# A change to a kernel

A Trainium2 kernel in raw Bass. Each change is traced through the code before it is run; then its result is given, and at the end why.

## The inputs

From the reference program:

~~~python
kernel_name = 'mk_flamingo_gated_d1_seqx_r4_7e499d'
~~~

The reference program's inputs, by name, type and shape:

~~~text
x: float32 [16, 128, 512]
ctx_2048: float32 [16, 128, 512]
g_xattn: float32 [1]
g_ffn: float32 [1]
L0_xattn_gamma: float32 []
L0_ffn_down_w: float32 [512, 256]
L0_ffn_down_b: float32 [256]
L0_ffn_up_w: float32 [256, 512]
L0_ffn_up_b: float32 [512]
L0_ffn_router_w: float32 [512, 8]
L0_ffn_router_b: float32 [8]
L0_ffn_shared_w1: float32 [256, 256]
L0_ffn_shared_b1: float32 [256]
L0_ffn_shared_w2: float32 [256, 256]
L0_ffn_shared_b2: float32 [256]
L0_ffn_core_w: float32 [512, 512]
L0_ffn_core_b: float32 [512]
L0_ffn_e0_w1: float32 [256, 256]
L0_ffn_e0_b1: float32 [256]
L0_ffn_e0_w2: float32 [256, 256]
L0_ffn_e0_b2: float32 [256]
L0_ffn_e1_w1: float32 [256, 512]
L0_ffn_e1_b1: float32 [512]
L0_ffn_e1_w2: float32 [512, 256]
L0_ffn_e1_b2: float32 [256]
L0_ffn_e2_w1: float32 [256, 768]
L0_ffn_e2_b1: float32 [768]
L0_ffn_e2_w2: float32 [768, 256]
L0_ffn_e2_b2: float32 [256]
L0_ffn_e3_w1: float32 [256, 1024]
L0_ffn_e3_b1: float32 [1024]
L0_ffn_e3_w2: float32 [1024, 256]
L0_ffn_e3_b2: float32 [256]
L0_ffn_e4_w1: float32 [256, 256]
L0_ffn_e4_b1: float32 [256]
L0_ffn_e4_w2: float32 [256, 256]
L0_ffn_e4_b2: float32 [256]
L0_ffn_e5_w1: float32 [256, 512]
L0_ffn_e5_b1: float32 [512]
L0_ffn_e5_w2: float32 [512, 256]
L0_ffn_e5_b2: float32 [256]
L0_ffn_e6_w1: float32 [256, 768]
L0_ffn_e6_b1: float32 [768]
L0_ffn_e6_w2: float32 [768, 256]
L0_ffn_e6_b2: float32 [256]
L0_ffn_e7_w1: float32 [256, 1024]
L0_ffn_e7_b1: float32 [1024]
L0_ffn_e7_w2: float32 [1024, 256]
L0_ffn_e7_b2: float32 [256]
~~~

## The kernel

This version passes the check below. Parts that the changes do not touch are left out, as marked.

~~~python
from contextlib import ExitStack
import numpy as np
import concourse.bass as bass
from concourse import mybir
F32 = mybir.dt.float32
F16 = mybir.dt.float16
U32 = mybir.dt.uint32
I32 = mybir.dt.int32
ALU = mybir.AluOpType
ACT = mybir.ActivationFunctionType
AX = mybir.AxisListType
P = 128
B, D, L = 16, 128, 512
NH, DH = 8, 16
QUADS = NH // 2
LB = L // P
SCALE = DH ** -0.5
EPS = 1e-5
HID = [256, 512, 768, 1024, 256, 512, 768, 1024]
E = len(HID)
LAT = 256
NT = sum(HID) // P
COST_LAMBDA = 1e-7
TILES = [h // P for h in HID] + [LAT // P]
FIRST = [sum(TILES[:e]) for e in range(E + 1)]
NTS = sum(TILES)
C_W1 = 0
C_W2 = C_W1 + NTS * LAT
C_DOWN = C_W2 + NTS * LAT
C_CORE = C_DOWN + LB * LAT
C_UP = C_CORE + LB * L
NCOL = C_UP + 2 * L
WCH = NCOL // B
PARTS = 3
K_QK = PARTS * DH
R_MAX = K_QK
HALF = 64
K_ID, K_M1, K_M2, K_ME, K_MO, K_PH, K_IOTA, K_COST, K_E = 0, 128, 256, 384, 385, 386, 388, 396, 428
NCONST = 460
G4 = 4
NG = B // G4
BLK = 256
ROWS = B * D
REGION = ROWS + BLK
DUMP = E * REGION
HALVES = [1 if t <= 4 else 2 for t in TILES[:E]]
HBASE = [sum(HALVES[:e]) for e in range(E)]
NJ = (2 * ROWS // BLK + E - 1) * 2 - HALVES.count(1)
# ... lines 49 to 51 left out
META = 16
ROW = 2 * LAT + 2 * META
class Tally:
    def __init__(self, sem, step=1):
        self.sem, self.step, self.value, self.at = sem, step, 0, {}
    def plan(self, *key, n=1):
        self.value += self.step * n
        self.at[key] = self.value
class Clock:
    def __init__(self, eng, period, setup, apart=False):
        self.eng, self.turn, self.period, self.setup = eng, None, period, setup
        self.apart = apart
    def wait(self, tally, *key, apart=False):
        if key not in tally.at:
            assert self.turn is None and key[0] < 0
            return
        v = tally.at[key]
        if self.turn is not None:
            later = (key[0] + self.period,) + key[1:]
            v = v + self.turn * (tally.at[later] - v)
            if apart or self.apart:
                v = self.eng.to_reg(v)
                self.eng.wait_ge(self.setup.sem, self.setup.value)
        self.eng.wait_ge(tally.sem, v)
    def index(self, n):
        return n if self.turn is None else n + self.turn * self.period
# ... lines 78 to 96 left out
def half_columns(b1):
    cols = []
    for e in range(E):
        for s in range(HALVES[e]):
            both = np.zeros((P, 8), np.float32)
            n = min(4, TILES[e] - 4 * s)
            both[:, :n] = b1[e][:, 4 * s:4 * s + n]
            both[:, 4:4 + n] = 1
            cols.append(both)
    return cols
def constants():
# ... lines 108 to 117 left out
    c[:, K_COST:K_COST + 4 * E] = np.tile(np.float32(COST_LAMBDA) * np.array([2 * LAT * h for h in HID], np.float32), 4)
# ... lines 119 to 130 left out
def program(nc, x, ctx_kv, gx, gf, gamma, wall, bcol, b2, rw, rb, upb, coreb, const, ones, out):
    x1s = nc.dram_tensor("x1_rows", [B, P, L], F32, kind="Internal").ap()
    us = nc.dram_tensor("u_rows", [B, P, L], F32, kind="Internal").ap()
    sq = nc.dram_tensor("q_scratch", [B, P, PARTS, L], F16, kind="Internal").ap()
    sk = nc.dram_tensor("k_scratch", [B, P, PARTS, L], F16, kind="Internal").ap()
    sd = nc.dram_tensor("den_scratch", [B, 2, NH, L], F32, kind="Internal").ap()
    with ExitStack() as whole:
        ps = lambda n, s, c: c.enter_context(nc.psum_tensor(n, s, F32))
        sb = lambda n, s, d=F32, c=whole: c.enter_context(nc.sbuf_tensor(n, s, d))
        sem = lambda n: whole.enter_context(nc.semaphore(n))
# ... lines 141 to 153 left out
            def both(name):
                def run(eng):
                    tail, rest = parts_b[name](eng)
                    parts_a[name](eng, tail)
                    rest()
                return run
# ... lines 160 to 164 left out
def attention(nc, c, keep, sb, ps, sem, x, ctx_kv, gx, gf, gamma, wall, const, ones, x1s, us, sq, sk, sd):
    cst, whi, wlo, gate = keep["cst"], keep["whi"], keep["wlo"], keep["gate"]
    ident = cst[:, K_ID:K_ID + P]
    A = lambda n, s, d=F32: sb(n, s, d, c)
# ... lines 169 to 172 left out
    def stacks(i):
        if i:
            A("gap", [P, 3, L])
        own = [A(f"{n}{i}", [P, 2, QUADS // 2, L], F16) for n in ("QS", "KS")]
        return own + [A(f"VT{i}", [P, LB, 2, QUADS, 32])]
# ... lines 178 to 182 left out
    QS, KS, VT = zip(*pair)
# ... lines 184 to 188 left out
    U = [A(f"U{g}", [P, L]) for g in range(2)]
# ... lines 190 to 197 left out
    ring = [ps(f"ring{i}", [P, L], c) for i in range(3)]
    pv = ps("pv", [P, L], c)
    T = lambda n, step=1: Tally(sem(n), step)
    t_cst, t_gates, t_one, t_vt, t_gate = T("a_cst", 16), T("a_gates", 16), T("a_ones", 16), T("a_vt"), T("a_gate")
# ... lines 202 to 209 left out
    t_max, t_dve, t_pool = T("dve_max"), T("dve_small"), T("pool")
    t_cst.plan("all")
    STEPS, BEHIND = 8, 7
# ... lines 213 to 233 left out
    WINDOWS = range(B + 2)
# ... lines 235 to 249 left out
    def dve_small(w):
        return ([(w + 1, "stats"), (w + 1, "aggr")] if w + 1 < B else []) + \
               ([(w - 2, "recip")] if 2 <= w < B else []) + \
               ([(w - 3, "xstats"), (w - 3, "xaggr")] if w >= 3 else []) + \
               ([(w - 2, "recip")] if B <= w < B + 2 else [])
# ... lines 255 to 293 left out
    def over_windows(eng, body, tail, apart=False):
        ck = Clock(eng, 2, t_cst, apart)
        for w in range(-1, 4):
            body(ck, w)
        with eng.Fori(0, (B - 6) // 2) as turn:
            ck.turn = turn
            body(ck, 4)
            body(ck, 5)
        ck.turn = None
        for w in range(B - 2, B + 2):
            tail.get(w, lambda: None)()
            body(ck, w)
    late = {}
    def sync(sp, tail):
        def stack(ck, b, g, side):
            scr, dst, stored = ((sq, QS[b % 2], t_sq), (sk, KS[b % 2], t_sk))[side]
            ck.wait(stored, b)
            ck.wait(t_ring, b - 2, "st", 4 * g + 3, 3)
            for a in range(2):
                src = scr[ck.index(b)].rearrange("(n a g d) r q -> g a (d r) n q", a=2, g=2, d=DH)[g, a]
                sp.dma_start(dst[HALF * a:HALF * a + K_QK, g, :, :], src).then_inc(t_stk[g][b % 2].sem, 16)
        def row_of_ones(i):
            for a in range(2):
                r = HALF * a + R_MAX
                sp.dma_start(KS[i][r:r + 1, :, :, :].rearrange("o g n q -> o (g n q)"), ones[:, 0:QUADS * L]).then_inc(t_one.sem, 16)
        def load_x(ck, b):
            ck.wait(t_pool, b - 2, "qf")
            sp.dma_start(xt[b % 2], x[ck.index(b)]).then_inc(t_x[b % 2].sem, 16)
        def load_ctx(ck, b):
            ck.wait(t_pool, b - 2, "kl")
            ck.wait(t_ring, b - 2, "vt", 1)
            sp.dma_start(ct[b % 2], ctx_kv[ck.index(b)]).then_inc(t_c[b % 2].sem, 16)
        def load_weights(ck, n):
            ck.wait(t_pool, n - 2, "wlo")
            sp.dma_start(wst[n % 2], wall[:, bass.ds(ck.index(n) * WCH, WCH)]).then_inc(t_wl[n % 2].sem, 16)
# ... lines 329 to 395 left out
        def last_x1():
            sp.wait_ge(t_pool.sem, t_pool.at[B - 1, "x1"])
            sp.dma_start(x1s[B - 1], ao[(B - 1) % 2][:, :]).then_inc(t_st.sem, 16)
        def last_u():
            sp.wait_ge(t_pool.sem, t_pool.at[B - 1, "u"])
            sp.dma_start(us[B - 1], un[:, :]).then_inc(t_us.sem, 16)
        late["sync"] = last_x1, last_u
        over_windows(sp, body, tail, apart=True)
    def tensor(pe, tail):
        pe.wait_ge(t_cst.sem, 16)
        def ring_free(ck, key):
            n = place[key] - 3
            if n >= 0:
                ck.wait(t_use, *ring_keys[n])
        def body(ck, w):
            if w < 0:
                return
            for kind, b, *rest in pe_jobs(w):
# ... lines 414 to 424 left out
                elif kind == "st":
                    s, j = rest
                    g, lb = s // 4, s % 4
                    if lb == 0 and j == 0:
                        ck.wait(t_m[g], b)
                        if b == 0 and g == 0:
                            pe.wait_ge(t_one.sem, 16 * 4)
                    key = (b, "st", s, j)
                    ring_free(ck, key)
# ... lines 434 to 452 left out
                elif kind == "m":
# ... lines 454 to 456 left out
                    ring_free(ck, key)
                    pe.transpose(ring[place[key] % 3][0:16, 0:P], mx[:, g, :, :].rearrange("p a k -> p (a k)"), ident).then_inc(t_ring.sem, 1)
                else:
                    a, = rest
# ... lines 461 to 469 left out
    def scalar(act, tail):
# ... lines 471 to 474 left out
        def max_row(ck, b, g):
            ck.wait(t_use, b, "m", g)
            act.dma_start(QS[b % 2][R_MAX:P:HALF, g, :, :].rearrange("a n q -> a (n q)"), mrow[g][:, :]).then_inc(t_m[g].sem, 16)
        def value_sums(ck, b, s):
            ck.wait(t_pv, b, s)
            ck.wait(t_pool, b - 1, "nb")
            ck.wait(t_ds, b - 1)
            act.copy(U[s // 4][:, :], pv[:, :]).then_inc(t_ev.sem, 1)
        def body(ck, w):
            if w < 0:
# ... lines 485 to 529 left out
    def vector(dve, tail):
        PLACED = {1: ("stats",), 2: ("aggr",), 5: ("recip",), 6: ("xstats",), 7: ("xaggr",)}
# ... lines 532 to 564 left out
        def last_stats():
            for what in ("xstats", "xaggr"):
                small(Clock(dve, 2, t_cst), B - 1, what)
# ... lines 568 to 642 left out
        def body(ck, w):
            for k in pool_jobs(w):
                tail.get(k, lambda: None)()
                job(ck, *k)
            if w < 0:
                pool.wait_ge(t_gate.sem, 1)
                pool.tensor_tensor(gate[:, 5:6], gate[:, 3:4], gate[:, 2:3], ALU.mult).then_inc(t_gate.sem, 1)
                pool.wait_ge(t_gate.sem, 2)
                pool.tensor_scalar(cme[:, 0:2], cst[:, K_ME:K_ME + 2], gate[:, 5:6], None, ALU.mult).then_inc(t_gate.sem, 1)
                pool.wait_ge(t_gate.sem, 3)
        def last_norm():
            for what in ("xnegm", "xveps", "xrstd", "u"):
                job(Clock(pool, 2, t_cst), B - 1, what)
        late["gpsimd"] = last_norm
        over_windows(pool, body, tail, apart=True)
    def free_stacks(eng):
        eng.wait_ge(t_ring.sem, t_ring.at[B - 2, "st", 7, 3])
    def free_scores(eng):
        eng.wait_ge(t_ring.sem, t_ring.at[B - 1, "st", 7, 3])
    def free_early(eng):
        eng.wait_ge(t_ring.sem, t_ring.at[B - 2, "st", 7, 3])
        eng.wait_ge(t_pv.sem, t_pv.at[B - 2, 7])
        eng.wait_ge(t_sq.sem, t_sq.value)
        eng.wait_ge(t_sk.sem, t_sk.value)
    def free_products(eng):
        eng.wait_ge(t_pv.sem, t_pv.value)
        eng.wait_ge(t_use.sem, t_use.value)
        eng.wait_ge(t_ev.sem, t_ev.value)
    def free_hosts(eng):
        eng.wait_ge(t_pool.sem, t_pool.at[B - 2, "wlo"])
        eng.wait_ge(t_ring.sem, t_ring.at[B - 1, "vt", 1])
    def free_weights(eng):
        eng.wait_ge(t_pool.sem, t_pool.at[B - 1, "wlo"])
    def free_last(eng):
        eng.wait_ge(t_st.sem, t_st.value)
        eng.wait_ge(t_us.sem, t_us.value)
    def free_sums(eng):
        eng.wait_ge(t_pool.sem, t_pool.at[B - 1, "nb"])
        eng.wait_ge(t_ds.sem, t_ds.value)
    def free_merged(eng):
        eng.wait_ge(t_pool.sem, t_pool.at[B - 1, "att"])
    def stored(eng, b):
        eng.wait_ge(t_st.sem, t_st.at[b,])
        eng.wait_ge(t_us.sem, t_us.at[b,])
    def scores_read(eng):
        eng.wait_ge(t_max.sem, t_max.value)
# ... lines 689 to 691 left out
def ffn(nc, c, keep, sb, ps, sem, ends, x1s, us, bcol, b2, rw, rb, upb, coreb, const, out):
    cst, whi, wlo, gate = keep["cst"], keep["whi"], keep["wlo"], keep["gate"]
    ident = cst[:, K_ID:K_ID + P]
    A = lambda n, s, d=F32: sb(n, s, d, c)
    X, XA, u = keep["X"], keep["XA"], keep["u"]
    gsc = nc.dram_tensor("g_rows", [DUMP + BLK, ROW // 2], F32, kind="Internal").ap()
    ysum = nc.dram_tensor("y_sums", [2 * (ROWS + BLK), LAT], F32, kind="Internal").ap()
    by_token = ysum.rearrange("(t p s) c -> p t s c", p=P, s=2)
    xbs = nc.dram_tensor("xb_rows", [B, P, L], F32, kind="Internal").ap()
    uh, ul = A("uh", [P, LB, L], F16), A("ul", [P, LB, L], F16)
# ... lines 702 to 711 left out
    Ga, Gb = A("Ga", [P, G4, E]), A("Gb", [P, G4, E])
    cs2, tabs, GT = A("cst2", [P, NCONST2]), A("tabs", [P, 8 * sum(HALVES)]), A("GT", [32, L])
    lower, everyone = cs2[:, K2_LT:K2_LT + P], cs2[:, K2_ONE:K2_ONE + P]
    rk, pk, slf = A("rk", [P, G4, E]), A("pk", [P, 2, G4, E]), A("slf", [P, NG, 2, G4])
    slots, gat = A("slots", [P, NG, 2, G4], U32), A("gat", [P, NG, 2, G4])
    nf, nz, ni, nb = A("nf", [P, E]), A("nz", [P, E], I32), A("ni", [P, E], I32), A("nb", [P, E], I32)
    hc = A("hc", [P, 4, 16])
    ro, wo, bo, eo = (A(n, [P, NJ], I32) for n in ("ro", "wo", "bo", "eo"))
    bcur = A("bcur", [P, 2, 8])
    meta = [A(f"meta{i}", [P, 2, META]) for i in range(4)]
    gcur, to = A("gcur", [P, 4, 2]), A("to", [P, 2, 2], U32)
    tmp = [v[:, :, :].rearrange("p k q -> p (k q)") for v in (uh, ul)]
    wide_, wide2 = (v.bitcast(F32)[:, 0:NJ * E].rearrange("p (j e) -> p j e", e=E) for v in tmp)
    tr = tmp[0].bitcast(F32)[:, NJ * E:NJ * (E + 3)].rearrange("p (n j) -> p n j", n=3)
    ti = tmp[1].bitcast(I32)[:, NJ * E:NJ * (E + 6)].rearrange("p (n j) -> p n j", n=6)
    sah_of = lambda r, i: sah[i] if i or r else lp[:, :].bitcast(F16)[:, 0:L]
    row_of = lambda r, i: rows[i] if i < 2 or r else firsts[i - 2]
# ... lines 729 to 732 left out
    XB = A("XB", [P, G4, L])
    ysb = [A(f"ysb{i}", [P, 2, LAT]) for i in range(2)]
    acc = A("acc", [P, B, LAT])
# ... lines 736 to 745 left out
    zrow = zs[:, :]
    halves = [acc[:, 8 * i:8 * i + 8, :].rearrange("p (t s) c -> p t (s c)", s=2) for i in range(2)]
    blank = flat(u)[:, 0:ROW].rearrange("p (a c) -> p a c", a=2)
    xl = [uf[:, k, :] for k in range(LB)] + [gf_[:, 0, :], gf_[:, 1, :], flat(gh).bitcast(F32), flat(gl).bitcast(F32)]
    xl += [XA[:, k, :] for k in range(G4)]
    oh, ol = ([flat(v)[:, i * 1024:(i + 1) * 1024].rearrange("p (k q) -> p k q", k=2) for i in range(2)] for v in (uh, ul))
    Y = [ps(f"Y{i}", [P, G4, LAT], c) for i in range(2)]
    EH = [ps(f"EH{i}", [P, 2, L], c) for i in range(2)]
    H = [EH[i // 2][:, i % 2, :] for i in range(4)]
    N = [Y[i // 2][:, 2 * (i % 2):2 * (i % 2) + 2, :].rearrange("p t q -> p (t q)") for i in range(4)]
    RT = [Y[1][:, 2 * i:2 * i + 2, :].rearrange("p t q -> p (t q)").bitcast(F16) for i in range(2)]
    EY = [Y[1][:, 2 * i:2 * i + 2, :] for i in range(2)]
    T = lambda n, step=1: Tally(sem(n), step)
    t_in, t_xs = T("f_in", 16), T("f_xb_out", 16)
    t_xx, t_uu = ([T(f"{n}{i}", 16) for i in range(2)] for n in ("f_x", "f_u"))
    t_in.plan("all", n=6)
    t_in2 = T("f_in2", 16)
    t_in2.plan("all", n=2)
    t_pe, t_act, t_dve, t_pool = T("f_pe"), T("f_act"), T("f_dve"), T("f_pool")
    t_sc = [T(f"scatter_out{i}", 16) for i in range(G4)]
    t_zr = T("zero_rows", 16)
    t_gt = [T(f"block_in{i}", 16) for i in range(4)]
    t_mt = [T(f"meta_in{i}", 16) for i in range(4)]
    t_ad = [T(f"y_added{i}", 16) for i in range(2)]
    t_as, t_dz = T("sums_out", 16), T("dump_zero", 16)
    t_al = [T(f"sums_in{g}", 16) for g in range(NG)]
    t_xl = [T(f"xb_in{i}", 16) for i in range(12)]
    t_o = T("f_out", 16)
    R_ = lambda names: [("r", n) for n in names]
    route_a = [f"max{t}" for t in range(G4)] + [f"idx{t}" for t in range(G4)] + ["ef", "m1", "m2", "ms", "cs", "ca"]
    route_p = ["psum", "prcp", "q2", "p2s", "dz"]
    route_b = ["rk", "p1", "p2", "sl", "su"]
    route_c = ["e1", "g1", "g2", "G1", "G2", "Gi", "G"]
    tables = ["nf", "nz", "ni", "nb", "H", "c1", "c2", "c3", "ex", "dx", "A", "M1", "r1", "M2", "r2", "pki", "D", "valid",
              "e", "h", "t", "f", "b", "sub", "ro0", "ro1", "ro2", "ro", "wo0", "wo", "bo0", "bo"]
    four = lambda name: [(name, k) for k in range(4)]
    def seq(engine, r):
        cur = lambda ops: [(r, *o) for o in ops if r < NG]
        old = lambda ops: [(r - 1, *o) for o in ops if r > 0]
        if r == 0:
            return [(0, *o) for o in {
                "pe": four("uT") + [("lg", 0), ("lt", 0), ("h", 0), ("h", 1), ("rk", 0)] + four("rt") + [("a", 0), ("a", 1), ("gt", 0)],
# ... lines 788 to 808 left out
    ENGINES = (("pe", t_pe), ("act", t_act), ("dve", t_dve), ("pool", t_pool))
    BODIES = range(NG)
# ... lines 811 to 829 left out
    ring = []
    for o in [o for r in BODIES for o in seq("pe", r) if o not in early]:
        if o[1] in ("uT", "lg", "lt", "h", "a", "gt", "core", "rk", "tot"):
            ring.append(o)
    place = {o: n for n, o in enumerate(ring)}
    bank = lambda *o: N[early[o]] if o in early else H[place[o] % 4]
    t_ah, t_sum = T("f_high"), T("f_sum")
    for j in range(NJ):
        t_gt[j % 4].plan(j)
        t_mt[j % 4].plan(j)
        t_ad[j % 2].plan(j, n=2)
        for n in range(2):
# ... lines 842 to 844 left out
            if n == 0 and j >= 1:
                t_dve.plan("E", j - 1, "y")
    t_dve.plan("E", NJ - 1, "y")
    for j in range(NJ + 1):
        if j < NJ:
            for n in range(2):
                t_pe.plan("E", j, "h", n)
        if j >= 1:
            t_pe.plan("E", j - 1, "y")
    t_bc, t_gc, t_to = T("f_bcur"), T("f_gcur"), T("f_to")
    for j in range(NJ):
        for t_ in (t_bc, t_gc, t_to):
            t_.plan(j)
    for r in range(NG):
        t_as.plan(r)
    C_ORDER = list(range(12, 16)) + list(range(12))
    C_GROUPS = [C_ORDER[4 * g:4 * g + 4] for g in range(NG)]
    C_STEPS = [("ot", 0, (0, 1))]
    for g in range(NG):
        C_STEPS += [("fin", g, (0, 1))] + ([("ot", g + 1, (0, 1))] if g + 1 < NG else []) + [("fin", g, (2, 3))]
    for i in range(G4):
        t_pe.plan(NG - 1, "core", i)
        t_dve.plan(NG - 1, "core", i)
    for kind, g, ns in C_STEPS:
        if kind == "ot":
            t_al[g].plan("C", g, n=2)
            for n in range(2):
                (t_pool if g else t_sum).plan("C", g, "sum", n)
        for n in ns:
            t_pe.plan("C", g, kind, n)
            t_dve.plan("C", g, "ol" if kind == "ot" else "fin", n)
            if kind == "ot":
                t_act.plan("C", g, "oh", n)
            else:
                t_o.plan("C", g, n)
    turned = lambda g, n: Y[0][:, 2 * n:2 * n + 2, :].rearrange("p t q -> p (t q)")
    where = {t: (xl[n], n) for n, t in enumerate(C_ORDER[4:])}
    for n, t in enumerate(C_ORDER[4:]):
        t_xl[n].plan(t)
    def summands(g, n):
        one, two = (halves[g % 2][:, :, k * LAT + n * P:k * LAT + (n + 1) * P] for k in range(2))
        return one, one, two
    t_z, t_zd, t_zp = T("f_z"), T("f_zd"), T("f_zp")
    def wait(eng, tally, *key):
        tally, key = moved.get((tally, key), (tally, key))
        if key in tally.at:
            eng.wait_ge(tally.sem, tally.at[key])
        else:
            assert key[0] in (-1, NG) or key[0] == "C" and key[1] < 0, key
    def sync(sp):
        def load_u(r):
            ends["stored"](sp, (r + 1) * G4 - 1)
            if r in (1, 3):
                wait(sp, t_pe, (0, 0, 0, 1)[r], "uT", LB - 1)
            elif r == 2:
                sp.wait_ge(t_z.sem, 4)
            sp.dma_start(ub[r][:, :, :], us[r * G4:(r + 1) * G4].rearrange("t p q -> p t q")).then_inc(t_uu[r % 2].sem, 16)
        def load_x(r):
            ends["stored"](sp, (r + 1) * G4 - 1)
            if r == 1:
                ends["products"](sp)
                for i in (2, 3):
                    wait(sp, t_sc[i], 0, i)
            if r >= 2:
                wait(sp, t_xs, r - 2)
            sp.dma_start(xb[r][:, :, :], x1s[r * G4:(r + 1) * G4].rearrange("t p q -> p t q")).then_inc(t_xx[r % 2].sem, 16)
        def in_15():
            ends["hosts"](sp)
            load_u(0)
            load_x(0)
        def in_16():
            load_u(1)
        def before_17():
            ends["scores_done"](sp)
            sp.dma_start(cs2[:, :], const[:, NCONST:NCONST + NCONST2]).then_inc(t_in2.sem, 16)
            sp.dma_start(tabs[:, :], bcol[:, NTS + 2:NTS + 2 + 8 * sum(HALVES)]).then_inc(t_in2.sem, 16)
        def tables_in():
            for dst, src in ((bc[:, :], bcol[:, 0:NTS + 2]), (b2s[:, :], b2), (rws[:, :, :], rw), (tb[:, :], upb.partition_broadcast(P)),
                             (lp[:, :], coreb.partition_broadcast(P)),
                             (rbb[:, :, :], rb.unsqueeze(0).broadcast_to([G4, E]).partition_broadcast(P))):
                sp.dma_start(dst, src).then_inc(t_in.sem, 16)
        def rest():
# ... lines 927 to 931 left out
            def sums(r):
                wait(sp, t_act, r, "acc", 1)
                sp.dma_start(by_token[:, G4 * r:G4 * r + G4, 0, :], acc[:, G4 * r:G4 * r + G4, :]).then_inc(t_as.sem, 16)
            blocks = lambda d: d.rearrange("(a p) c -> p a c", p=P)
            def fillers():
                wait(sp, t_dve, NG - 1, "r", "nz")
                for e in range(E):
                    v = sp.value_load(nz[0:1, e:e + 1], min_val=e * REGION, max_val=e * REGION + ROWS)
                    sp.dma_start(blocks(gsc[bass.ds(v, BLK), :]), blank).then_inc(t_zr.sem, 16)
            for r in range(NG - 1):
# ... lines 942 to 946 left out
                if r == 1:
                    sp.wait_ge(t_zd.sem, 9)
                    zeros = lambda n: zrow.unsqueeze(1).broadcast_to([P, n, LAT])
                    sp.dma_start(by_token[:, B:B + 2, 0, :], zeros(2)).then_inc(t_dz.sem, 16)
                    sp.dma_start(by_token[:, :, 1, :], zeros(B + 2)).then_inc(t_dz.sem, 16)
                for t in range(G4):
                    if r == 0 and t == 1:
# ... lines 954 to 964 left out
            def load(j):
                at = sp.value_load(ro[0:1, j:j + 1], min_val=0, max_val=DUMP)
                if j >= 4:
                    wait(sp, t_pe, "E", j - 4, "h", 1)
                sp.dma_start_transpose(gT[j % 4], gsc[bass.ds(at, BLK), 0:LAT].bitcast(F16)).then_inc(t_gt[j % 4].sem, 16)
                if j >= 4:
                    sp.wait_ge(t_gc.sem, t_gc.at[j - 4,])
                    sp.wait_ge(t_to.sem, t_to.at[j - 4,])
                sp.dma_start(meta[j % 4][:, :, :], blocks(gsc[bass.ds(at, BLK), LAT:LAT + META])).then_inc(t_mt[j % 4].sem, 16)
# ... lines 974 to 979 left out
            xloads = C_ORDER[4:12]
            for j in range(NJ - 3):
                load(j + 3)
                if j >= 3 and j % 3 == 0 and xloads:
                    t = xloads.pop(0)
                    sp.dma_start(where[t][0], xbs[t]).then_inc(t_xl[where[t][1]].sem, 16)
            assert not xloads
            wait(sp, t_pe, "E", NJ - 1, "h", 1)
            for t in C_ORDER[12:]:
                sp.dma_start(where[t][0], xbs[t]).then_inc(t_xl[where[t][1]].sem, 16)
            def load_sums(g, s):
                r = C_GROUPS[g][0] // G4
                sp.dma_start(halves[g % 2][:, :, s * LAT:(s + 1) * LAT], by_token[:, G4 * r:G4 * r + G4, s, :]).then_inc(t_al[g].sem, 16)
            for s in range(2):
                sp.wait_ge(t_ad[s].sem, t_ad[s].value)
                load_sums(0, s)
                load_sums(1, s)
            for g in range(2, NG):
                wait(sp, t_pe, "C", g - 2, "ot", 1)
                load_sums(g, 0)
                load_sums(g, 1)
            for g in range(NG):
                for i, t in enumerate(C_GROUPS[g]):
                    wait(sp, t_dve, "C", g, "fin", i)
                    sp.dma_start(out[t], XB[:, t - 12, :] if t >= 12 else where[t][0]).then_inc(t_o.sem, 16)
            sp.wait_ge(t_o.sem, t_o.value)
        return {"tables": tables_in, (B - 1, "column"): in_15, (B, "loads"): in_16, B + 1: before_17}, rest
    def tensor(pe):
        def three(dst, wc, mh, ml, first, last, swap=False, skip=False):
            for n, (a, b) in enumerate(((whi, mh), (wlo, mh), (whi, ml))):
                l, r = (b, a[:, wc]) if swap else (a[:, wc], b)
                m = pe.matmul(dst, l, r, start=first and n == 0, stop=last and n == 2, skip_group_check=skip)
            return m
        def bias_products(lo, hi):
            for n in range(lo, hi, 4):
                for k, (g_, w_, q) in enumerate((g_, w_, q) for g_, w_ in ((gbh, whi), (gbl, whi), (gbh, wlo)) for q in range(4)):
                    wc = slice(C_W2 + (n + q) * LAT, C_W2 + (n + q + 1) * LAT)
                    m = pe.matmul(Y[0][32 * q:32 * q + 32, 0, :], g_[:, n + q, :], w_[:, wc],
                                  start=(n == 0 and k < 4), stop=(n == NT - 4 and k >= 8))
            return m
        def bank_free(o):
            if place[o] >= 4:
                read_out(*ring[place[o] - 4])
        def read_out(q, name, i):
            if True:
                if name == "lt":
                    wait(pe, t_dve, q, "r", "lred")
                elif name == "core":
                    wait(pe, t_dve, q, "core", i)
                elif name in ("rk", "tot"):
                    wait(pe, t_dve, q, "r", "rk" if name == "rk" else "nf")
                elif name == "uT":
                    wait(pe, t_act, q, "uh", i)
                else:
                    wait(pe, t_act, q, name, i)
        def do(r, name, i):
# ... lines 1036 to 1042 left out
            if name == "uT":
                if i == 0:
                    wait(pe, t_uu[r % 2], r)
                for t in range(G4):
                    m = pe.transpose(dst[:, t * P:t * P + P], ub[r][:, t, i * P:i * P + P], ident)
            elif name == "lg":
                for k in range(LB):
                    wait(pe, t_act, r, "uT", k)
                    m = pe.matmul(dst[32 * k:32 * k + 32, :], rws[:, k, :], uf[:, k, :], start=True, stop=True)
            elif name == "lt":
                wait(pe, t_act, r, "lg", 0)
                for t in range(G4):
                    m = pe.transpose(dst[:, t * P:t * P + P], lp[:, t * P:t * P + P], ident)
            elif name == "h":
                for k in range(LB):
# ... lines 1058 to 1070 left out
            elif name == "rt":
# ... lines 1072 to 1076 left out
                elif r >= 1:
                    wait(pe, t_act, r - 1, "row", i + 2)
                for n, g_ in enumerate((gh, gl)):
                    for k in range(2):
                        c0 = (2 * n + k) * P
# ... lines 1082 to 1117 left out
        def core(r, i, dst):
            for k in range(LB):
                if i == 0:
                    wait(pe, t_act, r, "guh", k)
                    wait(pe, t_dve, r, "gul", k)
                c0, cols = C_CORE + k * L, slice(i * P, i * P + P)
                m = three(dst, slice(c0, c0 + L), guh[:, k, cols], gul[:, k, cols], k == 0, k == LB - 1, swap=True)
            return m
# ... lines 1126 to 1158 left out
        def rows_0(lo, hi):
            if lo == 0:
                ends["scores"](pe)
            for k in range(lo, hi):
                do(0, "uT", k)
        def logits_0():
            pe.wait_ge(t_in.sem, t_in.value)
            do(0, "lg", 0)
        def rest():
# ... lines 1168 to 1171 left out
            for o in seq("pe", 0):
                if o in early:
                    continue
                if o[1] == "rk":
                    pe.wait_ge(t_in2.sem, t_in2.value)
# ... lines 1177 to 1185 left out
                    do(*o)
            wait(pe, t_dve, NG - 1, "r", "wo")
            at = {}
            for j in range(NJ + 1):
                if j < NJ:
                    at[j] = pe.value_load(wo[0:1, j:j + 1], min_val=0, max_val=(NT - 4) * LAT)
                    hidden(j, at[j])
                if j >= 1:
                    output(j - 1, at[j - 1])
            for n in range(2):
                wait(pe, t_act, "E", NJ - 1, n)
                wait(pe, t_act, "E", NJ - 2, n)
            for i in range(G4):
                core(NG - 1, i, H[i]).then_inc(t_pe.sem, 1)
            for kind, g, ns in C_STEPS:
                if kind == "ot":
                    for n in range(2):
                        wait(pe, t_pool if g else t_sum, "C", g, "sum", n)
                        if g >= 1:
                            wait(pe, t_dve, "C", g - 1, "ol", n)
                        for i in range(G4):
                            m = pe.transpose(turned(g, n)[:, i * P:i * P + P], halves[g % 2][:, i, n * P:n * P + P], ident)
                        m.then_inc(t_pe.sem, 1)
                    continue
                for i in ns:
                    if g >= 1:
                        wait(pe, t_dve, "C", g - 1, "fin", i)
                    else:
                        wait(pe, t_dve, NG - 1, "core", i)
                    for k in range(2):
                        if i == 0:
                            wait(pe, t_dve, "C", g, "ol", k)
                        c0, cols = C_UP + k * L, slice(i * P, i * P + P)
                        m = three(H[i], slice(c0, c0 + L), oh[g % 2][:, k, cols], ol[g % 2][:, k, cols], k == 0, k == 1, swap=True)
                    m.then_inc(t_pe.sem, 1)
        places = {(B - 1, "pv", 0): lambda: rows_0(0, 2), (B - 1, "pv", 1): lambda: rows_0(2, LB), (B - 1, "pv", 3): logits_0,
                  (B - 1, "pv", 5): lambda: do(0, "lt", 0), (B - 1, "pv", 6): lambda: do(0, "h", 0)}
        return places, rest
    def scalar(act):
        def do(r, name, i):
            if (r, name, i) in place or (r, name, i) in early:
                src = bank(r, name, i)
                wait(act, t_pe, r, name, i)
            if name == "uT":
                wait(act, t_act, r - 1, "guh", i)
                wait(act, t_dve, r - 1, "gul", i)
                m = act.copy(uf[:, i, :], src)
            elif name == "uh":
                wait(act, t_pe, r - 1, "h", 1)
                m = act.copy(uh[:, i, :], bank(r, "uT", i))
            elif name == "lg":
                wait(act, t_pe, r - 1, "lt", 0)
                m = act.copy(lp[:, :], src)
            elif name == "h":
                wait(act, t_pool, r - 1, "gh", i)
# ... lines 1241 to 1252 left out
            elif name == "guh":
                wait(act, t_act, r, "gu", i)
                wait(act, t_pe, r - 1, "core", G4 - 1)
                m = act.copy(guh[:, i, :], uf[:, i, :])
            elif name == "row":
                wait(act, t_pe, r, "rt", i)
                wait(act, t_sc[i], r - 1, i)
                if r == 1 and i == 2:
                    ends["last"](act)
                m = act.copy(row_of(r, i)[:, 0:2 * LAT], RT[i % 2][:, 0:2 * LAT])
            elif name == "pexp":
                wait(act, t_dve, r, "r", "lcl")
# ... lines 1265 to 1274 left out
            elif name == "gt":
                wait(act, t_pe, r - 1, "y", 1)
                m = act.copy(GT[:, :], src[0:32, :])
            elif name == "acc":
                wait(act, t_pe, r, "y", 1)
# ... lines 1280 to 1282 left out
                if r == 0 and i == 1:
                    ends["merged"](act)
                m = act.copy(acc[:, G4 * r + 2 * i:G4 * r + 2 * i + 2, :], Y[0][:, 2 * i:2 * i + 2, :])
            m.then_inc(t_act.sem, 1)
        def columns(j):
            v = act.value_load(bo[0:1, j:j + 1], min_val=0, max_val=8 * (sum(HALVES) - 1))
            if j >= 2:
                wait(act, t_act, "E", j - 2, 1)
            act.copy(bcur[:, j % 2, :], tabs[:, bass.ds(v, 8)]).then_inc(t_bc.sem, 1)
        def gates(j):
            v = act.value_load(eo[0:1, j:j + 1], min_val=0, max_val=E - 1)
            wait(act, t_mt[j % 4], j)
            if j >= 4:
                wait(act, t_dve, "E", j - 4, "y")
            act.copy(gcur[:, j % 4, :].unsqueeze(2), meta[j % 4][:, :, bass.ds(v, 1)]).then_inc(t_gc.sem, 1)
        def rest():
            do(0, "e2", 0)
            ends["products"](act)
            for r in BODIES:
                for o in seq("act", r):
                    if r == 0 and o[1] in ("pexp", "e2"):
                        continue
                    if o == (0, "a", 0):
                        ends["sums"](act)
                    do(*o)
                    if o == (0, "guh", 3):
                        act.wait_ge(t_z.sem, 4)
                        act.copy(zs[:, :], Y[0][:, 0, :]).then_inc(t_z.sem, 1)
                    elif o == (0, "a", 1):
                        act.wait_ge(t_z.sem, 6)
                        act.copy(Z[:, :], Y[0][:, 2, :]).then_inc(t_z.sem, 1)
            wait(act, t_dve, NG - 1, "r", "bo")
            act.wait_ge(t_in2.sem, t_in2.value)
            act.wait_ge(t_xs.sem, t_xs.value)
            columns(0)
            for j in range(NJ):
                for n in range(2):
                    wait(act, t_pe, "E", j, "h", n)
# ... lines 1321 to 1323 left out
                    wait(act, t_bc, j)
                    for s in range(2):
                        tile = 2 * n + s
                        m = act.activation(af[j % 2][:, tile, :], EH[j % 2][:, n, s * BLK:(s + 1) * BLK], ACT.Gelu,
                                           bias=bcur[:, j % 2, tile:tile + 1], scale=bcur[:, j % 2, 4 + tile:5 + tile])
                    m.then_inc(t_act.sem, 1)
                    if j >= 2:
                        wait(act, t_pe, "E", j - 2, "y")
                    wait(act, t_act, "E", j, n)
                    act.copy(ah[j % 2][:, 2 * n:2 * n + 2, :], af[j % 2][:, 2 * n:2 * n + 2, :]).then_inc(t_ah.sem, 1)
                    if n == 0 and j + 1 < NJ:
                        columns(j + 1)
                    elif n == 1:
                        gates(j)
            for kind, g, ns in C_STEPS:
                for n in (ns if kind == "ot" else ()):
                    wait(act, t_pe, "C", g, "ot", n)
                    if g >= 2:
                        wait(act, t_pe, "C", g - 2, "fin", G4 - 1)
                    act.copy(oh[g % 2][:, n, :], turned(g, n)).then_inc(t_act.sem, 1)
        def biases():
            act.wait_ge(t_in.sem, t_in.value)
            act.activation(gb[:, :], bc[:, 0:NT], ACT.Gelu).then_inc(t_z.sem, 1)
        def exponents_0():
            ends["early"](act)
            do(0, "pexp", 1)
        return {"biases": biases, (B, "sums"): exponents_0}, rest
    def vector(dve):
        wide = lambda v: v.unsqueeze(2).broadcast_to([P, G4, E])
        R = lambda n: red[:, n, :]
        iota = cst[:, K_IOTA:K_IOTA + E].unsqueeze(1).broadcast_to([P, G4, E])
        per_j = lambda v: v.unsqueeze(1).broadcast_to([P, NJ, E])
        jota = cs2[:, K2_J:K2_J + NJ]
        k2 = lambda n: cs2[:, n:n + E]
        def route(r, what):
# ... lines 1359 to 1369 left out
            if what == "lsub":
                own("lmx")
                return dve.tensor_tensor(lg[:, :, :], lg[:, :, :], wide(R(0)), ALU.subtract)
            if what == "lcl":
                own("lsub")
# ... lines 1375 to 1548 left out
        def do(r, name, i):
            if name == "uf":
                wait(dve, t_pe, 0, "uT", i)
                m = dve.tensor_copy(uf[:, i, :], bank(0, "uT", i))
            elif name == "lpc":
                dve.wait_ge(t_zp.sem, 1)
                wait(dve, t_pe, 0, "lg", 0)
                m = dve.tensor_copy(lp[:, :], bank(0, "lg", 0))
            elif name == "ul":
                wait(dve, t_act, r, "uT", i)
                wait(dve, t_act, r, "uh", i)
                wait(dve, t_pe, r - 1, "h", 1)
                m = dve.tensor_tensor(ul[:, i, :], uf[:, i, :], uh[:, i, :], ALU.subtract)
            elif name == "gl":
                wait(dve, t_act, r, "h", i)
                wait(dve, t_pool, r, "gh", i)
                m = dve.tensor_tensor(gl[:, i, :], gf_[:, i, :], gh[:, i, :], ALU.subtract)
            elif name == "gul":
                wait(dve, t_act, r, "guh", i)
                m = dve.tensor_tensor(gul[:, i, :], uf[:, i, :], guh[:, i, :], ALU.subtract)
            elif name == "sal":
                wait(dve, t_pool, r, "sah", i)
                m = dve.scalar_tensor_tensor(out=sal[i], in0=sa[i], scalar=0.1, in1=sah_of(r, i),
                                             op0=ALU.mult, op1=ALU.subtract)
            elif name == "meta":
                if r == 1 and i == 2:
                    ends["last"](dve)
                wait(dve, t_dve, r, "r", "G")
                wait(dve, t_dve, r, "r", "Gi")
                wait(dve, t_sc[i], r - 1, i)
                m = dve.tensor_copy(row_of(r, i).bitcast(F32)[:, LAT:LAT + META], Gp[:, i, 0:META])
            elif name == "core":
                wait(dve, t_pe, r, "core", i)
                wait(dve, t_pool, r, "xb", i)
                src = bank(r, "core", i) if (r, "core", i) in place else H[i]
                m = dve.scalar_tensor_tensor(out=xb[r][:, i, :], in0=src, scalar=gate[:, 4:5],
                                             in1=xb[r][:, i, :], op0=ALU.mult, op1=ALU.add)
            elif name == "r":
                m = route(r, i)
            m.then_inc(t_dve.sem, 1)
        def constant_terms():
            dve.wait_ge(t_z.sem, 1)
            for e in range(E):
                n = slice(FIRST[e], FIRST[e] + TILES[e])
                m = dve.tensor_copy(gbh[:, n, e], gb[:, n])
            m.then_inc(t_z.sem, 1)
            dve.wait_ge(t_z.sem, 2)
            for e in range(E):
                n = slice(FIRST[e], FIRST[e] + TILES[e])
                m = dve.tensor_tensor(gbl[:, n, e], gb[:, n], gbh[:, n, e], ALU.subtract)
            m.then_inc(t_z.sem, 1)
        ops_0 = seq("dve", 0)
        upto = lambda o: ops_0.index(o) + 1
        def set_up():
# ... lines 1603 to 1609 left out
            dve.tensor_tensor(rbb[:, :, :], rbb[:, :, :], cst[:, K_COST:K_COST + G4 * E].rearrange("p (t e) -> p t e", t=G4),
                              ALU.subtract).then_inc(t_zd.sem, 1)
            dve.memset(Gp[:, :, :], 0.0).then_inc(t_zd.sem, 1)
            dve.wait_ge(t_zd.sem, 4)
            dve.memset(Gp[:, :, E:E + 1], 1.0).then_inc(t_zd.sem, 1)
            dve.tensor_copy(ident16, ident).then_inc(t_zd.sem, 1)
            dve.memset(carry[:, 0, :], 0.0).then_inc(t_zd.sem, 1)
            dve.wait_ge(t_zd.sem, 7)
            do(0, "lpc", 0)
        def select_0():
            for o in ops_0[LB + 1:upto((0, "r", "dz"))]:
                do(*o)
        def low_0():
            constant_terms()
            for o in ops_0[upto((0, "r", "dz")):upto((0, "gl", 1))]:
                do(*o)
        def rest():
# ... lines 1627 to 1630 left out
            for r in BODIES:
# ... lines 1632 to 1639 left out
                for o in (ops_0[upto((0, "gl", 1)):] if r == 0 else seq("dve", r)):
                    if o == (0, "sal", 0):
                        ends["late"]["vector"]()
                    do(*o)
            for j in range(NJ + 1):
                if j < NJ:
                    for n in range(2):
                        wait(dve, t_ah, "E", j, n)
                        if j >= 2:
                            wait(dve, t_pe, "E", j - 2, "y")
                        dve.tensor_tensor(al[j % 2][:, 2 * n:2 * n + 2, :], af[j % 2][:, 2 * n:2 * n + 2, :],
                                          ah[j % 2][:, 2 * n:2 * n + 2, :], ALU.subtract).then_inc(t_dve.sem, 1)
                        if n == 0 and j >= 1:
                            collect(j - 1)
                else:
                    collect(j - 1)
            for i in range(G4):
                do(NG - 1, "core", i)
            for kind, g, ns in C_STEPS:
                if kind == "ot":
                    if g == 0:
                        wait(dve, t_al[g], "C", g)
                        for n in ns:
                            dve.tensor_tensor(*summands(g, n), ALU.add).then_inc(t_sum.sem, 1)
                    for n in ns:
                        wait(dve, t_act, "C", g, "oh", n)
                        if g >= 2:
                            wait(dve, t_pe, "C", g - 2, "fin", G4 - 1)
                        dve.tensor_tensor(ol[g % 2][:, n, :], turned(g, n), oh[g % 2][:, n, :], ALU.subtract).then_inc(t_dve.sem, 1)
                    continue
                for i in ns:
                    t = C_GROUPS[g][i]
                    wait(dve, t_pe, "C", g, "fin", i)
                    dst = XB[:, t - 12, :] if t >= 12 else where[t][0]
                    if t < 12:
                        wait(dve, t_xl[where[t][1]], t)
                    dve.scalar_tensor_tensor(out=dst, in0=H[i], scalar=gate[:, 4:5], in1=dst,
                                             op0=ALU.mult, op1=ALU.add).then_inc(t_dve.sem, 1)
        def collect(j):
            wait(dve, t_mt[j % 4], j)
            if j >= 2:
                wait(dve, t_ad[j % 2], j - 2)
            dve.tensor_scalar(to[:, j % 2, :], meta[j % 4][:, :, META - 1], float(j % 2), None, ALU.add).then_inc(t_to.sem, 1)
            wait(dve, t_pe, "E", j, "y")
            dve.wait_ge(t_gc.sem, t_gc.at[j,])
            dve.tensor_tensor(ysb[j % 2][:, :, :], EY[j % 2], gcur[:, j % 4, :].unsqueeze(2).broadcast_to([P, 2, LAT]),
                              ALU.mult).then_inc(t_dve.sem, 1)
        return {(B - 2, "recip"): set_up, (B - 2, "xstats"): select_0, (B - 1, "recip"): low_0}, rest
    def gpsimd(pool):
        cast = lambda dst, src, by=1.0: pool.tensor_scalar(dst, src, by, 1.0, ALU.mult, ALU.mult)
        def do(r, name, i):
            if name == "sc":
                wait(pool, t_dve, r, "meta", i)
                wait(pool, t_act, r, "row", i)
                wait(pool, t_dve, r, "r", "su")
                for k in range(2):
                    pool.indirect_dma_start(out=gsc[:, :], out_offset=bass.IndirectOffsetOnAxis(ap=slots[:, r, k, i:i + 1], axis=0),
                                            in_=row_of(r, i).bitcast(F32), in_offset=None).then_inc(t_sc[i].sem, 16)
                return
            if name == "uhp":
                wait(pool, t_dve, 0, "uf", i)
                m = cast(uh[:, i, :], uf[:, i, :])
            elif name == "gh":
                wait(pool, t_act, r, "h", i)
                wait(pool, t_pe, r - 1, "rt", G4 - 1)
                m = cast(gh[:, i, :], gf_[:, i, :])
            elif name == "xb":
                wait(pool, t_xx[r % 2], r)
                if r == 0 and i == 0:
                    pool.wait_ge(t_zp.sem, 2)
                m = pool.tensor_tensor(xb[r][:, i, :], xb[r][:, i, :], tb[:, :], ALU.add)
            m.then_inc(t_pool.sem, 1)
        ops_0 = seq("pool", 0)
        def some(*names):
            def run():
                for o in ops_0:
                    if o[1:] in names or o[1] in names:
                        if o == (0, "uhp", 0):
                            ends["stacks"](pool)
                        elif o == (0, "gh", 0):
                            ends["early"](pool)
                        do(*o)
            return run
        def output_bias():
            pool.wait_ge(t_in.sem, t_in.value)
            pool.tensor_tensor(tb[:, :], tb[:, :], lp[:, :], ALU.add).then_inc(t_zp.sem, 1)
            pool.wait_ge(t_zp.sem, 1)
            pool.tensor_scalar(tb[:, :], tb[:, :], gate[:, 4:5], 1.0, ALU.mult, ALU.mult).then_inc(t_zp.sem, 1)
        def rest():
# ... lines 1729 to 1734 left out
            def add(j):
                wait(pool, t_dve, "E", j, "y")
                pool.wait_ge(t_to.sem, t_to.at[j,])
                if j >= 2:
                    wait(pool, t_ad[j % 2], j - 2)
                elif j == 0:
                    pool.wait_ge(t_as.sem, t_as.value)
                    pool.wait_ge(t_dz.sem, 32)
                for a in range(2):
                    pool.indirect_dma_start(out=ysum[:, :], out_offset=bass.IndirectOffsetOnAxis(ap=to[:, j % 2, a:a + 1], axis=0),
                                            in_=ysb[j % 2][:, a, :], in_offset=None, compute_op=ALU.add).then_inc(t_ad[j % 2].sem, 16)
            for j in range(NJ):
                add(j)
            for g in range(1, NG):
                wait(pool, t_al[g], "C", g)
                for n in range(2):
                    pool.tensor_tensor(*summands(g, n), ALU.add).then_inc(t_pool.sem, 1)
        return {(0, "whi"): output_bias, (B - 3, "xnegm"): some(("uhp", 0), ("uhp", 1)),
                (B - 2, "att"): some(("uhp", 2), ("uhp", 3), "xb"), (B - 2, "xnegm"): some("gh")}, rest
    return {"sync": sync, "tensor": tensor, "scalar": scalar, "vector": vector, "gpsimd": gpsimd}
def kernel(**inputs):
# ... lines 1756 to 1766 left out
    args = {n: nc.dram_tensor(f"in_{n}", a.shape, mybir.dt.from_np(a.dtype), kind="ExternalInput").ap()
            for n, a in data.items()}
    out = nc.dram_tensor("out_0", (B, D, L), F32, kind="ExternalOutput").ap()
# ... lines 1770 to 1773 left out
~~~

## The check

Each version is built for the chip and then run in the instruction-level simulator with its race detector on. The run must end, and the outputs must be finite and agree with the reference within bounds. A version can fail by a data race, a semaphore race, a deadlock, NaN or inf, wrong values, a read of memory that it has not written, or a refusal by the build. The simulator fills memory that was never written with NaN and refuses most reads of bytes that still belong to an earlier tile.

## Change 1, to the kernel above

~~~diff
--- before.py
+++ after.py
@@ -769,6 +769,7 @@
     t_ad = [T(f"y_added{i}", 16) for i in range(2)]
     t_as, t_dz = T("sums_out", 16), T("dump_zero", 16)
     t_al = [T(f"sums_in{g}", 16) for g in range(NG)]
+    t_one = [T(f"row_sums_in{i}", 16) for i in range(G4)]
     t_xl = [T(f"xb_in{i}", 16) for i in range(12)]
     t_o = T("f_out", 16)
     R_ = lambda names: [("r", n) for n in names]
@@ -859,17 +860,25 @@
         t_as.plan(r)
     C_ORDER = list(range(12, 16)) + list(range(12))
     C_GROUPS = [C_ORDER[4 * g:4 * g + 4] for g in range(NG)]
-    C_STEPS = [("ot", 0, (0, 1))]
+    C_STEPS = [("first", 0, range(G4))]
     for g in range(NG):
         C_STEPS += [("fin", g, (0, 1))] + ([("ot", g + 1, (0, 1))] if g + 1 < NG else []) + [("fin", g, (2, 3))]
     for i in range(G4):
         t_pe.plan(NG - 1, "core", i)
         t_dve.plan(NG - 1, "core", i)
     for kind, g, ns in C_STEPS:
+        if kind == "first":
+            for i in ns:
+                t_one[i].plan("C", i)
+                t_sum.plan("C", g, "sum", i)
+                t_pe.plan("C", g, "ot", i)
+                t_act.plan("C", g, "oh", i)
+                t_dve.plan("C", g, "ol", i)
+            continue
         if kind == "ot":
             t_al[g].plan("C", g, n=2)
             for n in range(2):
-                (t_pool if g else t_sum).plan("C", g, "sum", n)
+                t_pool.plan("C", g, "sum", n)
         for n in ns:
             t_pe.plan("C", g, kind, n)
             t_dve.plan("C", g, "ol" if kind == "ot" else "fin", n)
@@ -878,6 +887,8 @@
             else:
                 t_o.plan("C", g, n)
     turned = lambda g, n: Y[0][:, 2 * n:2 * n + 2, :].rearrange("p t q -> p (t q)")
+    token = lambda i: Y[i // 2][:, 2 * (i % 2), :].rearrange("p (n q) -> p n q", n=2)
+    own_cols = lambda v, i: v[0][:, :, i * P:(i + 1) * P]
     where = {t: (xl[n], n) for n, t in enumerate(C_ORDER[4:])}
     for n, t in enumerate(C_ORDER[4:]):
         t_xl[n].plan(t)
@@ -992,10 +1003,12 @@
                 sp.dma_start(halves[g % 2][:, :, s * LAT:(s + 1) * LAT], by_token[:, G4 * r:G4 * r + G4, s, :]).then_inc(t_al[g].sem, 16)
             for s in range(2):
                 sp.wait_ge(t_ad[s].sem, t_ad[s].value)
-                load_sums(0, s)
+            for i, t in enumerate(C_GROUPS[0]):
+                sp.dma_start(halves[0][:, i, :].rearrange("p (s c) -> p s c", s=2), by_token[:, t, :, :]).then_inc(t_one[i].sem, 16)
+            for s in range(2):
                 load_sums(1, s)
             for g in range(2, NG):
-                wait(sp, t_pe, "C", g - 2, "ot", 1)
+                wait(sp, t_pe, "C", g - 2, "ot", G4 - 1 if g == 2 else 1)
                 load_sums(g, 0)
                 load_sums(g, 1)
             for g in range(NG):
@@ -1198,11 +1211,19 @@
             for i in range(G4):
                 core(NG - 1, i, H[i]).then_inc(t_pe.sem, 1)
             for kind, g, ns in C_STEPS:
+                if kind == "first":
+                    for i in ns:
+                        wait(pe, t_sum, "C", g, "sum", i)
+                        if i >= 2:
+                            wait(pe, t_dve, "E", NJ - 4 + i, "y")
+                        for n in range(2):
+                            m = pe.transpose(token(i)[:, n, :], halves[0][:, i, n * P:n * P + P], ident)
+                        m.then_inc(t_pe.sem, 1)
+                    continue
                 if kind == "ot":
                     for n in range(2):
-                        wait(pe, t_pool if g else t_sum, "C", g, "sum", n)
-                        if g >= 1:
-                            wait(pe, t_dve, "C", g - 1, "ol", n)
+                        wait(pe, t_pool, "C", g, "sum", n)
+                        wait(pe, t_dve, "C", g - 1, "ol", n)
                         for i in range(G4):
                             m = pe.transpose(turned(g, n)[:, i * P:i * P + P], halves[g % 2][:, i, n * P:n * P + P], ident)
                         m.then_inc(t_pe.sem, 1)
@@ -1213,7 +1234,9 @@
                     else:
                         wait(pe, t_dve, NG - 1, "core", i)
                     for k in range(2):
-                        if i == 0:
+                        if g == 0 and k == 0:
+                            wait(pe, t_dve, "C", g, "ol", i)
+                        elif g >= 1 and i == 0:
                             wait(pe, t_dve, "C", g, "ol", k)
                         c0, cols = C_UP + k * L, slice(i * P, i * P + P)
                         m = three(H[i], slice(c0, c0 + L), oh[g % 2][:, k, cols], ol[g % 2][:, k, cols], k == 0, k == 1, swap=True)
@@ -1336,6 +1359,9 @@
                     elif n == 1:
                         gates(j)
             for kind, g, ns in C_STEPS:
+                for i in (ns if kind == "first" else ()):
+                    wait(act, t_pe, "C", g, "ot", i)
+                    act.copy(own_cols(oh, i), token(i)).then_inc(t_act.sem, 1)
                 for n in (ns if kind == "ot" else ()):
                     wait(act, t_pe, "C", g, "ot", n)
                     if g >= 2:
@@ -1655,12 +1681,20 @@
                     collect(j - 1)
             for i in range(G4):
                 do(NG - 1, "core", i)
+            def token_sum(i):
+                wait(dve, t_one[i], "C", i)
+                one, two = (halves[0][:, i, k * LAT:(k + 1) * LAT] for k in range(2))
+                dve.tensor_tensor(one, one, two, ALU.add).then_inc(t_sum.sem, 1)
             for kind, g, ns in C_STEPS:
+                if kind == "first":
+                    token_sum(0)
+                    for i in ns:
+                        if i + 1 < G4:
+                            token_sum(i + 1)
+                        wait(dve, t_act, "C", g, "oh", i)
+                        dve.tensor_tensor(own_cols(ol, i), token(i), own_cols(oh, i), ALU.subtract).then_inc(t_dve.sem, 1)
+                    continue
                 if kind == "ot":
-                    if g == 0:
-                        wait(dve, t_al[g], "C", g)
-                        for n in ns:
-                            dve.tensor_tensor(*summands(g, n), ALU.add).then_inc(t_sum.sem, 1)
                     for n in ns:
                         wait(dve, t_act, "C", g, "oh", n)
                         if g >= 2:
~~~

### Trace

1. The hunks in order.
 - `t_one`: four new DMA tallies `row_sums_in0..3` inside `ffn`.
 - `C_STEPS` opens with `("first", 0, range(G4))` in place of `("ot", 0, (0, 1))`. Planning adds four keys each on `t_sum`, `t_pe`, `t_act`, `t_dve`, and one per `t_one[i]`.
 - `token(i)` is a PSUM view in `Y[i // 2]`; `own_cols` is a column view of `oh[0]`/`ol[0]`.
 - SP: group 0 is loaded by four per-token DMAs into `halves[0]`; the g == 2 reload waits for "ot" 3.
 - PE: a "first" branch of transposes; "ot" always waits on the pool and on the previous "ol"; "fin" waits per token in group 0.
 - ACT: a copy `token(i)` -> `own_cols(oh, i)`.
 - DVE: `token_sum` and a per-token subtract; the old g == 0 sum block goes.

2. Constants. `ROWS` = 2048 and 2*2048/256 = 16. `TILES[:E]` = 2,4,6,8,2,4,6,8, so `HALVES` has four ones. `NJ` = (16+7)*2-4 = 42. `C_GROUPS` = [12..15], [0..3], [4..7], [8..11].

3. Are plan order and issue order equal on each counter?
 - PE plans core 0..3, ot(0) 0..3, fin(0) 0,1, ot(1) 0,1, fin(0) 2,3. The PE code issues `core` four times, then walks `C_STEPS` with one increment per token (after n = 1), which is the same sequence.
 - ACT plans oh(0) 0..3, then oh(1) 0,1, and copies in that order.
 - DVE plans core 0..3, ol(0) 0..3, fin(0) 0,1, ol(1). It issues `do(NG - 1, "core", i)`, then four subtracts, then fin.
 - `t_sum` gets values 1..4 from `token_sum(0)`, `(1)`, `(2)`, `(3)`. The printed lines have no other increment of it.
 - `t_one[i]` is planned at 16 and one DMA adds 16. `t_al[0]` is neither planned nor incremented now, and its printed wait is removed with the block. `t_al[1]` keeps two loads and n=2.
 The counts agree.

4. Does the per-token DMA move the right bytes? `halves[0]` is [P, 4, 512]; `halves[0][:, i, :]` split with s=2 is [P, 2, 256], 512 contiguous floats of `acc`. `by_token[:, t, :, :]` is [P, 2, 256] with row 2*(128t+p)+s. For i=0, t=12, column s*256+c receives sum s of token 12; for i=3, t=15. The former `load_sums(0, s)` took `12:16` and put half s at the same columns. Shapes and contents match. The partition is dim 0, and no later dim steps partitions.

5. Is the DRAM source complete, and is `halves[0]` free? Both `sp.wait_ge(t_ad[s].sem, t_ad[s].value)` now precede the loads, which is stronger than before for s=0. The adds were issued after `pool.wait_ge(t_as.sem, t_as.value)` and the `t_dz` wait, so the zeroing and the `acc` stores have landed. Each DMA wait is for the full count, which the Trainium skill's "DMA: Bandwidth & Descriptors" gives as the point at which the data has landed. Each `t_one[i]` has one DMA, so no early partial count from another transfer can satisfy a wait.

6. Can the g=2 reload overwrite live rows of `halves[0]`? SP waits for `"C", 0, "ot", G4 - 1`, the transpose of token 3. PE issued it after `t_sum` reached 4, so all DVE sums are finished, and the earlier transposes precede it in PE order. For g=3, `halves[1]` waits for ot(1) 1, a planned key. The pool sums group 2 only after `t_al[2]`. Nothing is exposed.

7. PSUM placement. Each `Y` is 4 x 256 floats, two banks. `token(0)` is Y0 bank 0, `token(1)` Y0 bank 1, `token(2)` Y1 bank 0, `token(3)` Y1 bank 1, each using the first 1 KiB. Tokens 2 and 3 are a new use of Y1, where `EY` lives. Could DVE still be reading an `EY`? The wait is `"E", NJ - 4 + i, "y"`: i=2 gives block 40, parity 0, `EY[0]`, bank 0; i=3 gives block 41, parity 1, `EY[1]`, bank 1. Those are the last users of exactly those banks. DVE also issues `token_sum` after `collect(41)`. PE's own writes to Y1 come earlier in program order, and matmuls complete in that order. For Y0, tokens 0 and 1 have no extra wait; the old `turned(0, n)` used the same two banks after the `t_sum` wait. The `acc`, `zs` and `Z` reads of Y0 are ACT copies issued before ACT's block loop. PE's final `wait(pe, t_act, "E", NJ - 1, n)` is above all of them, so they are ordered directly.

8. Two transposes share each token bank. Does the second destroy the first? The Trainium skill's "PSUM — Partial Sum Buffer" says a start flag clears bits and not data, and that packed transposes are fine because nothing accumulates. The columns 0:128 and 128:256 are disjoint. The increment is on the second, and ACT waits for it.

9. Bank sharing between engines. ACT reads `token(i)` after ot i; DVE reads it after `wait(dve, t_act, "C", g, "oh", i)`; so ACT and DVE are serial on a bank. PE meanwhile writes another token's bank or H. The next writer of Y0 is ot(1): n=0 writes bank 0 after `"C", 0, "ol", 0`, n=1 writes bank 1 after ol 1. Token 0 and token 1 sit in exactly those banks, so the mapping n to token n holds, and ol n implies oh n. No bank is written under a reader.

10. Is the layout in `oh`/`ol` the one the matmul reads? Formerly `oh[0][:, n, i*P:...]` held the transpose of `halves[0][:, i, n*P:...]`. `token(i)[:, n, :]` is that transpose, and `own_cols` is `oh[0][:, :, i*P:(i+1)*P]`, [P, 2, 128] on both sides. Fin i reads `oh[0][:, k, cols]` with the same `cols` for k=0,1. PE waits for `ol` i at k == 0 for each i in 0..3, in both the (0, 1) and (2, 3) steps; this covers both k. For g >= 1, i=0 still waits for ol 0 and 1. H[i] is free because the DVE `core` increments come before any ol increment.

11. Reuse of `oh[0]` at g=2: ACT and DVE wait for `"C", 0, "fin", G4 - 1`, still planned. The first write into `uh`/`ul` for `oh[0]`/`ol[0]` follows ot(0) 0, as before; PE's earlier `h` products come before it in its queue, and DVE's table work is before its own block loop.

12. Could the pipeline lock? DVE runs sum 0, sum 1, waits oh 0, ol 0, sum 2, waits oh 1, ol 1, sum 3, waits oh 2, ol 2, waits oh 3, ol 3. PE needs sum i for token i, and for tokens 2 and 3 also the `"y"` of blocks 40 and 41, which DVE issues before any `token_sum`; ACT needs only ot i. SP issues all loads without waiting on them. No wait points forward.

13. Operand rules. The subtract has one PSUM input and one SBUF input and writes F16 to SBUF. `token_sum` is in place with identical output and first input, both SBUF inputs starting at partition 0. The ACT copy reads PSUM and writes SBUF. Four semaphores are added; the total cannot be formed because `attention`'s are partly left out, though the printed `ffn` ones number some dozens against the 256 on the core, of which some are reserved.

14. Left-out lines: parts of `hidden`, `output`, `seq` and `rest`, and the table `moved`. A use there of `token` or `t_one` as other names cannot be excluded, nor relied upon.

15. Weighing: no fault follows from the printed lines. The riskiest new access is the transpose of tokens 2 and 3 into Y1, which `wait(pe, t_dve, "E", NJ - 4 + i, "y")` closes with the matching parity; next is ot(1) over tokens 0 and 1, closed by the wait for ol n. The forecast is that the version passes.

Verdict before the run: it passes the check (chance of passing: 91 in 100).

### Result

The version passed the check.

## Why change 1 passed

A near version failed with a data race:

~~~text
RaceCondition: Single-core race (core 0)
WRITE(acc) without proper synchronization with prior op WRITE(acc) that updates row_sums_in2 to 16, but this WRITE only waited on row_sums_in2 >= 0. Both are SDMA packets (numbered per (queue, engine) ring, over the whole run, in the order their producers registered them): prior is packets on HWDGE queue of SP (qSPDynamicHW) engines 0,1,2,3,4,5,6,7,8,9,10,11,12,13,14,15 (#517 on engine 0); current is packets on HWDGE queue of SP (qSPDynamicHW) engines 0,1,2,3,4,5,6,7,8,9,10,11,12,13,14,15 (#521 on engine 0): same ring (engine 0), but no packet from #517 up to (not including) #521 carries DMB o [cut]
[cut]
~~~

From that version to this one:

~~~diff
--- before.py
+++ after.py
@@ -1009,5 +1009,5 @@
                 load_sums(1, s)
             for g in range(2, NG):
-                wait(sp, t_pe, "C", g - 2, "ot", 1)
+                wait(sp, t_pe, "C", g - 2, "ot", G4 - 1 if g == 2 else 1)
                 load_sums(g, 0)
                 load_sums(g, 1)
~~~

The reload of group 2 writes `halves[0]`, the same columns of `acc` that the four per-token loads of group 0 fill. It could most easily break on the wait before `load_sums(2, 0)`. In the passing version SP waits for `"C", 0, "ot", G4 - 1`, the transposes of token 3. PE issued them after `t_sum` reached 4. DVE reached 4 only after its waits on all of `t_one[0]` to `t_one[3]`. So every per-token load has landed and every row has been summed and transposed before SP overwrites it.

The near version waited for `"ot", 1`. That key is reached once `t_sum` is 2, which proves only that the loads of tokens 0 and 1 landed. `token_sum(2)` comes after DVE's wait on `"oh", 0` and subtract of token 0, and nothing in `"ot", 1` implies it. The message names this: the later WRITE(acc) waited only on `row_sums_in2 >= 0`, and both writes are on SP's queue. The Trainium skill's "DMA: Bandwidth & Descriptors" says two DMAs through one queue are not ordered in their writes, and that only the full semaphore count shows landing. That rule decides the case. Token 3's load was exposed likewise, though the printed part of the message names only `row_sums_in2`.

The trace in hindsight. The forecast was right. Step 6 decided it: it followed `"C", 0, "ot", G4 - 1` back to `t_sum` at 4, which the near run shows to be needed. It did not spell out the link from `t_sum` to the four `t_one` waits, but its "all DVE sums are finished" implies it. Recounted: `NJ` is 42, blocks 40 and 41 use `EY[0]` and `EY[1]`, and `t_sum` ends at 4. The simulator pass settles its open doubts, the left-out lines of step 14 and the semaphore total of step 13, for this check only; on a chip they were not run.

To carry over. When one wait guarding a buffer's reload is kept while the buffer's first fill is split into several DMAs with their own semaphores, check that the waited key implies the arrival and last read of every piece, because one queue does not order the two writes.
